# A change to a kernel

A Trainium2 kernel in raw Bass for eight cores. Each change is traced through the code before it is run; then its result is given, and at the end why.

## The inputs

From the reference program:

~~~python
kernel_name = 'mk_recurrent_d1_jaxref_2048_f9881f'
def setup_inputs(seed: int = 0):
    np.random.seed(seed)
    _w = jnp.asarray
    def _L0_attn_setup():
        import jax, jax.numpy as jnp
        import numpy as np
        H = 16
        KVH = 4
        D = 128
        HID = 2048
        EPS = 1e-06
        GROUPS = H // KVH
        def elu_plus_one(x):
            return jax.nn.elu(x) + 1.0
        def _repeat_kv(x, b, s):
            x = x.reshape(b, s, KVH, 1, D)
            x = jnp.broadcast_to(x, (b, s, KVH, GROUPS, D))
            return x.reshape(b, s, H * D)
        def _split_heads(x, b, s, nh):
            return x.reshape(b, s, nh, D).transpose(0, 2, 1, 3)
        key = jax.random.key(seed)
        ks = jax.random.split(key, 8)
        s = 0.02
        return {'hidden_states': jax.random.normal(ks[0], (2, 4096, HID), jnp.float32), 'Wq': jax.random.normal(ks[1], (H * D, HID), jnp.float32) * s, 'bq': jnp.zeros((H * D,), jnp.float32), 'Wk': jax.random.normal(ks[2], (KVH * D, HID), jnp.float32) * s, 'bk': jnp.zeros((KVH * D,), jnp.float32), 'Wv': jax.random.normal(ks[3], (KVH * D, HID), jnp.float32) * s, 'bv': jnp.zeros((KVH * D,), jnp.float32), 'Wo': jax.random.normal(ks[4], (HID, H * D), jnp.float32) * s}
    _L0_attn_in = _L0_attn_setup()
    def _L0_ffn_setup():
        import jax, jax.numpy as jnp
        import numpy as np
        @jax.custom_vjp
        def ste_sign(x):
            return jnp.sign(x)
        def _ste_fwd(x):
            return (jnp.sign(x), None)
        def _ste_bwd(_, g):
            return (g,)
        ste_sign.defvjp(_ste_fwd, _ste_bwd)
        D_MODEL = 2048
        D_HIDDEN = 8192
        key = jax.random.key(seed)
        k_x, k_up, k_dn = jax.random.split(key, 3)
        x = jax.random.normal(k_x, (2, 2048, D_MODEL), dtype=jnp.float32)
        up_weight = jax.random.normal(k_up, (D_HIDDEN, D_MODEL), dtype=jnp.float32) * 0.02
        down_weight = jax.random.normal(k_dn, (D_MODEL, D_HIDDEN), dtype=jnp.float32) * 0.02
        up_scale = jnp.ones((D_HIDDEN,), dtype=jnp.float32)
        down_scale = jnp.ones((D_MODEL,), dtype=jnp.float32)
        output_scale = jnp.ones((1,), dtype=jnp.float32)
        return {'x': x, 'up_weight': up_weight, 'down_weight': down_weight, 'up_scale': up_scale, 'down_scale': down_scale, 'output_scale': output_scale}
    _L0_ffn_in = _L0_ffn_setup()
    _d = {
        "L0_attn_hidden_states": _L0_attn_in["hidden_states"],
        "L0_attn_Wq": _L0_attn_in["Wq"],
        "L0_attn_bq": _L0_attn_in["bq"],
        "L0_attn_Wk": _L0_attn_in["Wk"],
        "L0_attn_bk": _L0_attn_in["bk"],
        "L0_attn_Wv": _L0_attn_in["Wv"],
        "L0_attn_bv": _L0_attn_in["bv"],
        "L0_attn_Wo": _L0_attn_in["Wo"],
        "L0_ffn_up_weight": _L0_ffn_in["up_weight"],
        "L0_ffn_down_weight": _L0_ffn_in["down_weight"],
        "L0_ffn_up_scale": _L0_ffn_in["up_scale"],
        "L0_ffn_down_scale": _L0_ffn_in["down_scale"],
        "L0_ffn_output_scale": _L0_ffn_in["output_scale"],
    }
    _x0 = _d["L0_attn_hidden_states"]
    _d["L0_attn_hidden_states"] = jax.random.normal(jax.random.fold_in(jax.random.key(seed), 1), (4, 4096, 2048), dtype=_x0.dtype)
    del _x0
    return _d
~~~

## The kernel

This version passes the check below. Parts that the changes do not touch are left out, as marked.

~~~python
import numpy as np
from contextlib import ExitStack
import concourse.bass as bass
import concourse.mybir as mybir
from concourse.bass_utils import run_bass_kernel_spmd
F32 = mybir.dt.float32
BF16 = mybir.dt.bfloat16
FP8 = mybir.dt.float8e4
AF = mybir.ActivationFunctionType
ALU = mybir.AluOpType
B, S, DM, H, KVH, DH = 4, 4096, 2048, 16, 4, 8192
KD = KVH * 128
# ... lines 13 to 15 left out
T = S // 2
NSUB = S // 128
NOWN = T // 128
NG = DM // 512
KB = 1024
NQ = H // 2
# ... lines 22 to 28 stand in the diff
W1 = dict(p1="a11", p2="a12", p3="s4", p4="a22", p5="s1", p6="s2", p7="s3")
X1 = dict(p1="b11", p2="b21", p3="b22", p4="t4", p5="t1", p6="t2", p7="t3")
# ... lines 31 to 43 stand in the diff
def build():
    nc = bass.Bass("TRN2", target_bir_lowering=False)
# ... lines 46 to 50 left out
    wo_pre = ext("wo_pre", [4, 128, 8 * 1024])
    up_pre = ext("up_pre", [HC, 128, DM])
    dn_pre = ext("dn_pre", [NJ, 128, 4 * 1024])
# ... lines 54 to 62 left out
    aS = ext("aS", [14, 128, 8 * 512], "Internal", BF16)
    hS = ext("hS", [4, 14, 128, 8 * 512], "Internal", BF16)
    wS = ext("wS", [4, 7, 128, 8 * 1024], "Internal", FP8)
    sS = ext("sS", [T // 128, NG, 128, 512], "Internal", BF16)
    with ExitStack() as top:
        def sem(name):
            return top.enter_context(nc.semaphore(name))
# ... lines 70 to 88 left out
        r0 = sb("r0", [128, 7 * 16 * KB // 2], BF16)
        r1 = sb("r1", [128, 92 * KB // 2], BF16)
        def part(slab, kb0, nbytes, dt):
            b0 = int(kb0 * KB)
            piece = slab[:, b0 // 2:(b0 + nbytes) // 2]
            return piece if dt == BF16 else piece.bitcast(dt)
# ... lines 95 to 105 left out
        bk_bc = part(r1, 88, 2 * KB, F32)
        bv_bc = part(r1, 90, 2 * KB, F32)
        BUNPOS = dict(a11=0, a12=1, a21=2, s1=2, a22=3, s2=4, s3=5, s4=6)
        def bun(g, name):
# ... lines 110 to 120 stand in the diff
        hst_blocks = part(r1, 59, 4 * KB, BF16)
        hst_sums = part(r1, 63, 8 * KB, BF16)
        a11 = [part(r1, 71, 2 * KB, BF16), part(r1, 89, 2 * KB, BF16)]
        c_s1 = part(r1, 73, 4 * KB, F32)
# ... lines 125 to 129 left out
        rec = [part(r1, 38 + 2 * i, 2 * KB, F32) for i in range(2)]
        e_q = part(r1, 85, 4 * KB, F32)
        hr = [part(r1, k, 8 * KB, BF16) for k in (28, 0, 42, 14)]
        acc1 = ([part(r0, 96 + 2 * i, 2 * KB, F32) for i in range(8)] +
# ... lines 134 to 142 stand in the diff
               [part(r1, 81 + 2 * i, 2 * KB, F32) for i in range(4)])
        x_ld = [part(r0, 88 + 2 * i, 2 * KB, F32) for i in range(4)]
        with ExitStack() as pa:
            ps_tr = [pa.enter_context(nc.psum_tensor(f"ps_tr{i}", [128, DM], BF16))
                     for i in range(2)]
            ps_k = pa.enter_context(nc.psum_tensor("ps_k", [128, 512], F32))
            ps_v = pa.enter_context(nc.psum_tensor("ps_v", [128, 512], F32))
            ps_kv = pa.enter_context(nc.psum_tensor("ps_kv", [128, KD], F32))
            ps_ks = pa.enter_context(nc.psum_tensor("ps_ks", [128, KVH], F32))
        PA = top.enter_context(nc.psum_tensor("psA", [128, 1024], F32))
        PB = top.enter_context(nc.psum_tensor("psB", [128, 1024], F32))
# ... lines 154 to 156 left out
        CHAIN = dict(p1=PA, p2=PA, p6=PB, p7=PB, p4=PB, p5=PC, p3=PC)
        BK = [PA[:, 0:512], PA[:, 512:1024], PB[:, 0:512], PB[:, 512:1024],
# ... lines 159 to 171 left out
        xn_s = sem("xn_s")
# ... lines 173 to 188 left out
        p_s = {p: sem(f"{p}_s") for p in PROD1}
# ... lines 190 to 204 left out
        rel_s = sem("rel_s")
        hsum_s = sem("hsum_s")
# ... lines 207 to 216 stand in the diff
        hused_s = sem("hused_s")
        wd_in = [sem(f"wd_in{i}") for i in range(8)]
        wused_s = sem("wused_s")
        mm2_s = sem("mm2_s")
# ... lines 221 to 227 stand in the diff
        t1_s = sem("t1_s")
        tmul_s = sem("tmul_s")
# ... lines 230 to 232 left out
        y_out = [sem(f"y_out{i}") for i in range(8)]
        def xn_dst(st):
            if st < NOWN:
                half = r0[:, (st // 8) * 16384:(st // 8 + 1) * 16384]
# ... lines 237 to 241 left out
            tile = [a11[g % 2], hst("a22"), hst("a12"), hst("a21")][r // 2]
            return tile[:, (r % 2) * 512:(r % 2 + 1) * 512]
# ... lines 244 to 258 stand in the diff
                if st == 0:
                    e.wait_ge(ident_s, 2)
                if st >= 2:
                    e.wait_ge(fm_s, st - 1)
                for dc in range(DC):
                    mm = e.transpose(ps_tr[st % 2][:, dc * 128:(dc + 1) * 128],
                                     xn_tm[st % 3][:, dc * 128:(dc + 1) * 128], ident[:])
                mm.then_inc(tr_s, 1)
            def kv_sum(st):
# ... lines 268 to 272 left out
                for kh in range(KVH):
                    first = st == 0 and kh == 0
                    final = st == NSUB - 1 and kh == KVH - 1
                    cols = slice(kh * 128, (kh + 1) * 128)
# ... lines 277 to 386 left out
            def bank_free(stage, pi, tq, b):
                k = group(stage, pi, tq)
                if k == 0:
                    if b == 0:
                        e.wait_ge(rel_s, 4 * (NU - 1) + 1)
                        e.wait_ge(attn_s, 8 * NQ)
                    elif b == 2:
                        e.wait_ge(c21_s, NPAIR)
                    elif b == 4:
                        e.wait_ge(c12_s, NPAIR)
# ... lines 397 to 413 stand in the diff
                            e.wait_ge(wo_in[WOPOS[p]], 64)
                        else:
                            e.wait_ge(wot_s, dict(p5=4, p6=8, p7=12, p4=16)[p])
                    return wo_b[WOPOS[p]]
                i = pi * 4 + kt
                if tq == 0:
                    e.wait_ge(wd_in[i % 8], 16 * (i // 8 + 1))
                return wd[i % 8]
            def bank_product(b, h, w, first, final):
                tt, piece = b // 2, b % 2
                for c in range(8):
                    mm = e.matmul(
                        BK[b],
                        hr[h % 4][:, c * 512 + tt * 128:c * 512 + (tt + 1) * 128],
                        w[:, c * 1024 + piece * 512:c * 1024 + (piece + 1) * 512],
                        start=(first and c == 0), stop=(final and c == 7))
                return mm
            for stage in range(2):
                n_kt = KT[stage]
                for k in range(14):
# ... lines 434 to 447 stand in the diff
                        e.wait_ge(h_in[h % 4], 16 * (h // 4 + 1))
                        w = second_operand(stage, pi, tq, kt)
                        for b in range(8):
                            if kt == 0:
                                bank_free(stage, pi, tq, b)
                            mm = bank_product(b, h, w, kt == 0, kt == n_kt - 1)
                            if kt == n_kt - 1:
                                mm.then_inc(mm2_s, 1)
                            elif b == 7:
                                mm.then_inc(hused_s, 1)
        def vector_program(e):
# ... lines 459 to 482 left out
            def x_sum(k):
                quarter, which = k // 4, k % 4
                cols = slice(quarter * 2048, (quarter + 1) * 2048)
                def q(name):
                    return x_block(name)[:, cols]
                if k == 0:
                    e.wait_ge(vps_s, NOWN)
# ... lines 490 to 495 stand in the diff
                    op = e.tensor_tensor(q("t1"), q("b12"), q("b11"), ALU.subtract)
                elif which == 2:
                    op = e.tensor_tensor(q("t2"), q("b22"), q("t1"), ALU.subtract)
                else:
                    op = e.tensor_tensor(q("t4"), q("b21"), q("t2"), ALU.subtract)
# ... lines 501 to 609 left out
            def attn_mult(g, r):
                n = 8 * g + r
                e.wait_ge(rec_s, n + 1)
                e.wait_ge(pm_s, n + 1)
                if r == 0 and g >= 2:
                    e.wait_ge(a11_out[g % 2], 16 * (g // 2))
                if r == 2 and g >= 1:
                    e.wait_ge(blk_out, 16 * g)
                    e.wait_ge(hsum_s, 4 * g)
                e.tensor_tensor(attn_dst(n), PM[:, :], rec[n % 2], ALU.mult).then_inc(attn_s, 1)
            w_sums(0)
            for g in range(NPAIR):
# ... lines 622 to 640 left out
                if old is not None:
                    attn_mult(old, 4)
# ... lines 643 to 652 stand in the diff
                    h_sums_first(old)
                if NQ < g < NPAIR - 1:
# ... lines 655 to 669 left out
            def wo_sum(k):
                which, cols = k // 4, slice(k % 4 * 2048, (k % 4 + 1) * 2048)
                b11, b21, b12, b22, t2, t1 = [w[:, cols] for w in wo_b]
                if which == 0:
                    if k == 0:
                        e.wait_ge(wo_in[0], 64)
                        e.wait_ge(wo_in[2], 64)
                    op = e.tensor_tensor(t1, b12, b11, ALU.subtract)
                elif which == 1:
                    if k == 4:
                        e.wait_ge(wo_in[3], 64)
                    e.wait_ge(wot_s, k - 3)
                    op = e.tensor_tensor(t2, b22, t1, ALU.subtract)
                elif which == 2:
                    op = e.tensor_tensor(b12, b22, b12, ALU.subtract)
                else:
                    if k == 12:
                        e.wait_ge(mm2_s, 8 * group(0, 2, 0))
                    e.wait_ge(wot_s, k - 7)
                    op = e.tensor_tensor(b21, b21, t2, ALU.subtract)
                op.then_inc(wot_s, 1)
            def finish(n):
                k, t = n % 4, t_g[n % 8]
# ... lines 693 to 768 stand in the diff
                e.wait_ge(aggr, st + 1)
                if st >= 4:
# ... lines 771 to 773 left out
                e.activation(rstd[sl][:], lnv[sl][:], AF.Exp, scale=-0.5).then_inc(rstd_s, 1)
            def ln_apply(st):
                e.wait_ge(negmr_s, st + 1)
                if st >= 3:
# ... lines 778 to 783 stand in the diff
            e.dma_start(bk_bc, bk_d[0:1, :].broadcast_to([128, KD])).then_inc(smalls_in, 16)
            e.dma_start(bv_bc, bv_d[0:1, :].broadcast_to([128, KD])).then_inc(smalls_in, 16)
# ... lines 786 to 790 left out
            for st in range(NSUB):
                if st + 3 < NSUB:
                    ln_rstd(st + 3)
                e.wait_ge(kneg_s, st + 1)
# ... lines 795 to 800 stand in the diff
                    e.wait_ge(sk_s, NSUB)
                elif g <= NQ:
                    e.wait_ge(sq_s, 4 * (g - 1) + 3)
                else:
                    e.wait_ge(rel_s, 4 * (g - 1 - NQ) + 3)
                e.copy(c_s1, PA[:, :]).then_inc(s1_s, 1)
            def copy_c11(g):
                e.wait_ge(p_s["p2"], g + 1)
# ... lines 809 to 822 left out
            def recip(g, r):
# ... lines 824 to 829 left out
                e.activation(rec[n % 2], rec[n % 2], AF.Exp, scale=-1.0).then_inc(rec_s, 1)
            def sign_w(g, half):
                if half == 0:
# ... lines 833 to 846 stand in the diff
                    e.wait_ge(p_s["p2"], g + 1)
                    e.wait_ge(a11_out[g % 2], 16 * (g // 2))
                    e.wait_ge(hsum_s, 4 * (g - 1))
                    op = e.activation(a11[g % 2], PA[:, :], AF.Relu, scale=usc[:, f:f + 1])
                else:
# ... lines 852 to 855 left out
                    op = e.activation(hst(["a11", "a22", "a12", "a21"][k]), CQ[k], AF.Relu,
                                      scale=usc[:, f:f + 1])
                op.then_inc(rel_s, 1)
            for g in range(NPAIR):
                old = g - 1 if 1 <= g <= NQ else None
# ... lines 861 to 871 left out
                if old is not None:
                    recip(old, 7)
                if NQ <= g + 1 < NPAIR:
                    sign_w(g + 1, 0)
                if g >= NQ:
# ... lines 877 to 884 stand in the diff
                    exp_q(g, 1)
                    recip(g, 2)
                    exp_q(g, 2)
                else:
                    relu(g, 1)
# ... lines 890 to 896 stand in the diff
                    y_out[n % 8], 16)
            for stage in range(2):
                for tq in range(2):
                    for b in range(8):
                        pos = tq * 8 + b
                        e.wait_ge(mm2_s, 8 * group(stage, 0, tq) + b + 1)
                        if stage == 0:
                            if pos == 8:
                                e.wait_ge(blk_out, 16 * NPAIR)
# ... lines 906 to 912 stand in the diff
                        e.wait_ge(tmul_s, n + 1)
                        e.activation(t_g[n % 8], t_g[n % 8], AF.Silu,
                                     scale=os_bc[:]).then_inc(silu_s, 1)
# ... lines 916 to 919 left out
        def gpsimd_program(e):
            for i in range(4):
                cols = slice(i * 4 * KD, (i + 1) * 4 * KD)
# ... lines 923 to 928 left out
            for i in range(4):
                cols = slice(i * 4 * KD, (i + 1) * 4 * KD)
                e.dma_start(wvb[:, cols], wv_cm[:, cols]).then_inc(wv_in[i], 16)
            def load_w(g):
# ... lines 933 to 940 left out
                else:
                    e.wait_ge(p_s["p3"], g - 1 if g <= NQ + 1 else g - 2)
                for half in range(2):
                    if g < NQ:
                        src = wq_pre[g + half * NQ, :, :]
                    else:
# ... lines 947 to 976 stand in the diff
                if g == NQ:
                    load_w(NQ + 1)
                elif g > NQ and g + 2 < NPAIR:
# ... lines 980 to 1012 stand in the diff
                e.dma_start(s_ld[k], sS[tok, nn, :, :]).then_inc(s_in[k], 16)
                e.dma_start(x_ld[k], x_own[tok * 128:(tok + 1) * 128, cols]).then_inc(xr_in[k], 16)
            def residual(n):
                k, t = n % 4, t_g[n % 8]
                e.wait_ge(gs_s, n + 1)
                e.wait_ge(xr_in[k], 16 * (n // 4 + 1))
                e.tensor_tensor(t, t, x_ld[k], ALU.add).then_inc(yadd_s, 1)
# ... lines 1020 to 1025 left out
        def sync_program(e):
            def x_load(st):
                sl = st % 3
                src = x_own if st < NOWN else x_oth
                rows = (st % NOWN) * 128
                if st >= 3:
# ... lines 1032 to 1037 stand in the diff
            e.wait_ge(wk_in[3], 16)
            x_load(2)
            e.wait_ge(wv_in[1], 16)
            for st in range(NSUB):
                if st == 1:
# ... lines 1043 to 1048 stand in the diff
                else:
                    i = g - NQ
                    dst = hS[i // 8, b0:b0 + nb, :, i % 8 * 512:(i % 8 + 1) * 512]
                return dst.rearrange("b p n -> p b n")
            def a11_store(g):
                if g < NQ:
                    e.wait_ge(attn_s, 8 * g + 2)
                else:
                    e.wait_ge(rel_s, 4 * (g - NQ) + 1)
                e.dma_start(act_view(g, 12, 2), a11[g % 2].rearrange(
                    "p (b n) -> p b n", b=2)).then_inc(a11_out[g % 2], 16)
            def blocks_store(g):
                if g < NQ:
                    e.wait_ge(attn_s, 8 * g + 6)
                else:
                    e.wait_ge(rel_s, 4 * (g - NQ) + 3)
                e.dma_start(act_view(g, 0, 4), hst_blocks.rearrange(
                    "p (b n) -> p b n", b=4)).then_inc(blk_out, 16)
            def sums_store(g):
# ... lines 1068 to 1078 stand in the diff
                    e.wait_ge(sum_out, 16 * NQ)
                    e.wait_ge(a11_out[0], 16 * (NQ // 2))
                    e.wait_ge(a11_out[1], 16 * (NQ // 2))
                    e.wait_ge(p_s["p3"], NPAIR - 2)
                elif h == 1:
                    e.wait_ge(p_s["p3"], NPAIR - 1)
                elif h == 2:
                    e.wait_ge(jsg_s, 2 * NJ)
                elif h == 3:
                    e.wait_ge(p_s["p3"], NPAIR)
                elif h >= 4:
                    k = h - 4
                    if k < NHO:
                        e.wait_ge(mm2_s, 8 * (k + 1))
                    else:
                        k -= NHO
                        full = k // 4
                        if k % 4 == 3:
                            e.wait_ge(mm2_s, 8 * (NHO + full + 1))
                        else:
                            e.wait_ge(hused_s, 3 * full + k % 4 + 1)
                if h == NHO:
                    e.wait_ge(blk_out, 16 * NPAIR)
                    e.wait_ge(sum_out, 16 * NPAIR)
                    e.wait_ge(a11_out[0], 16 * (NPAIR // 2))
# ... lines 1104 to 1151 stand in the diff
                k = h - NHO
                pi, tq, kt = k // 8, k // 4 % 2, k % 4
                if tq == 0 and pi + 1 < 7:
# ... lines 1155 to 1157 left out
            for k in range(8):
                e.wait_ge(y_out[k], 16 * (NE // 8))
# ... lines 1160 to 1172 left out
    wo_b = Wo.T.reshape(2, 8, 128, 2, 1024).transpose(0, 3, 2, 1, 4).reshape(2, 2, 128, 8 * 1024)
# ... lines 1174 to 1177 left out
        wo_pre=np.ascontiguousarray(
            np.stack([wo_b[0, 0], wo_b[1, 0], wo_b[0, 1], wo_b[1, 1]])),
        up_pre=np.ascontiguousarray(
            up.reshape(HC, 128, DC, 128).transpose(0, 3, 2, 1).reshape(HC, 128, DM)),
        dn_pre=np.ascontiguousarray(np.concatenate(
            [dn_b[0, :, :, 0], dn_b[1, :, :, 0], dn_b[1, :, :, 1], dn_b[0, :, :, 1]], axis=2)),
# ... lines 1184 to 1216 left out
~~~

## The check

Each version is built for the chip and then run in the instruction-level simulator with its race detector on. The run must end, and the outputs must be finite and agree with the reference within bounds. A version can fail by a data race, a semaphore race, a deadlock, NaN or inf, wrong values, a read of memory that it has not written, or a refusal by the build. The simulator fills memory that was never written with NaN and refuses most reads of bytes that still belong to an earlier tile.

## Change 1, to the kernel above

~~~diff
--- before.py
+++ after.py
@@ -22,7 +22,8 @@
 NU = HC // 2
 NPAIR = NQ + NU
 NJ = NU
-J0 = 6
+NKV = 6
+J0 = 9
 SLOT = [g % 2 if g < NQ else (g - NQ) % 3 for g in range(NPAIR)]
 LOADS = [sum(1 for k in range(g + 1) if SLOT[k] == SLOT[g]) for g in range(NPAIR)]
 PROD1 = ["p1", "p6", "p2", "p7", "p5", "p4", "p3"]
@@ -31,13 +32,18 @@
 RPOS = dict(b11=0, b21=1, b12=2, t1=2, b22=3, t2=4, t3=5, t4=6)
 NSLOT = {8: 0, 9: 1, 12: 2, 13: 3, 1: 4, 2: 5, 4: 6, 5: 7}
 MSLOT = {10: 0, 11: 1, 0: 2, 1: 3, 3: 4, 4: 5, 6: 6, 7: 7}
-PROD2 = ["p1", "p2", "p6", "p7", "p5", "p4", "p3"]
+PROD2 = [["p1", "p2", "p3", "p6", "p5", "p7", "p4"],
+         ["p1", "p2", "p6", "p7", "p5", "p4", "p3"]]
 HBLK = dict(p2=0, p4=1, p5=2, p6=3, p7=4, p3=5, p1=6)
 WBLK = dict(p1=0, p2=1, p3=2, p7=3, p5=4, p6=5, p4=6)
 WOPOS = dict(p1=0, p2=1, p3=3, p6=4, p7=2, p5=5, p4=1)
-EMIT = dict(p2=0, p5=1, p4=2, p3=3)
-SUMS = dict(p6=0, p7=1, p5=2)
+EMIT = [dict(p2=0, p5=1, p7=2, p4=3), dict(p2=0, p5=1, p4=2, p3=3)]
+LOWER = [("p7", "p4"), ("p5", "p4")]
+RIGHT = [("p5", "p7"), ("p5", "p3")]
+SUMS = [dict(p3=0, p6=1, p5=2, p7=3), dict(p6=0, p7=1, p5=2)]
 KT = [1, 4]
+LAST = [(b, kt) for b in range(2) for kt in range(3)] + [(0, 3), (1, 3)] + [
+    (b, kt) for b in range(2, 8) for kt in range(4)]
 NHO = 14
 NHD = 56
 NE = 64
@@ -110,11 +116,15 @@
             return part(r1, 14 * SLOT[g] + 2 * BUNPOS[name], 2 * KB, BF16)
         def bun_tile(g, half):
             return part(r1, 14 * SLOT[g] + 4 * half, 4 * KB, BF16)
-        jraw = part(r1, 42, 8 * KB, BF16)
         JFPOS = dict(b11=0, b21=1, b22=2, b12=3, t3=3, t1=4, t2=5, t4=6)
-        jf_all = part(r1, 50, 7 * KB, FP8)
-        def jf(name):
-            return part(r1, 50 + JFPOS[name], KB, FP8)
+        def job_raw(k, half):
+            slab, kb0 = (r0, 64 + 8 * (k % 2)) if k < NKV else (r1, 42)
+            return part(slab, kb0 + 4 * half, 4 * KB, BF16)
+        def job_sign(k, kb0, n):
+            slab, base = (r0, 96 + 8 * (k % 2)) if k < NKV else (r1, 50)
+            return part(slab, base + kb0, n * KB, FP8)
+        def jf(k, name):
+            return job_sign(k, JFPOS[name], 1)
         HPOS = dict(a21=0, a12=1, a22=2, s1=3, s2=4, s3=5, s4=6)
         def hst(name):
             return part(r1, 57 + 2 * HPOS[name], 2 * KB, BF16)
@@ -134,9 +144,9 @@
                 [part(r1, 57 + 2 * i, 2 * KB, F32) for i in range(8)])
         acc3 = [part(r1, k, 2 * KB, F32)
                 for k in (8, 10, 12, 22, 24, 26, 36, 38, 40, 50, 52, 54, 73, 75, 77, 79)]
-        s_st = [part(r1, 85 + i, KB, BF16) for i in range(4)]
+        s_st = [part(r1, 81 + i, KB, BF16) for i in range(8)]
         wo_b = [part(r0, 16 * i, 16 * KB, BF16) for i in range(6)]
-        wd = [part(r0, k, 8 * KB, FP8) for k in (0, 8, 16, 24, 32, 40, 64, 72)]
+        wd = [part(r0, k, 8 * KB, FP8) for k in (0, 8, 64, 72, 32, 40, 16, 24)]
         dsb = part(r0, 48, 8 * KB, F32)
         s_ld = [part(r0, 56 + i, KB, BF16) for i in range(4)]
         t_g = ([part(r0, 80 + 2 * i, 2 * KB, F32) for i in range(4)] +
@@ -207,10 +217,10 @@
         a11_out = [sem(f"a11_out{i}") for i in range(2)]
         blk_out = sem("blk_out")
         sum_out = sem("sum_out")
-        j_in = sem("j_in")
+        j_in = [sem(f"j_in{i}") for i in range(2)]
         jsg_s = sem("jsg_s")
         jt_s = sem("jt_s")
-        j_out = sem("j_out")
+        j_out = [sem(f"j_out{i}") for i in range(2)]
         wo_in = [sem(f"wo_in{i}") for i in range(4)]
         wot_s = sem("wot_s")
         h_in = [sem(f"h_in{i}") for i in range(4)]
@@ -221,7 +231,7 @@
         eva_s = sem("eva_s")
         evd_s = sem("evd_s")
         se_s = sem("se_s")
-        s_out = [sem(f"s_out{i}") for i in range(4)]
+        s_out = [sem(f"s_out{i}") for i in range(8)]
         dsb_in = sem("dsb_in")
         s_in = [sem(f"s_in{i}") for i in range(4)]
         xr_in = [sem(f"xr_in{i}") for i in range(4)]
@@ -244,15 +254,18 @@
         def attn_head(n):
             g, r = n // 8, n % 8
             return g + NQ if r // 2 in (1, 2) else g
+        def job_of(g):
+            return g - J0 + NKV if J0 <= g < J0 + NJ - NKV else None
         def group(stage, pi, tq):
             return stage * 14 + pi * 2 + tq
         def sums_before(stage, p, tq):
-            return ((stage * 3 + SUMS[p]) * 2 + tq) * 8
-        def emission(p, pos):
+            return ((stage * len(SUMS[0]) + SUMS[stage][p]) * 2 + tq) * 8
+        def emission(stage, n):
+            p = [q for q in EMIT[stage] if EMIT[stage][q] == n // 16][0]
+            pos = n % 16
             tq, tt, piece = pos // 8, pos % 8 // 2, pos % 2
-            tok = tq * 4 + tt + (8 if p in ("p5", "p4") else 0)
-            n = piece + (2 if p in ("p5", "p3") else 0)
-            return tok, n
+            tok = tq * 4 + tt + (8 if p in LOWER[stage] else 0)
+            return tok, piece + (2 if p in RIGHT[stage] else 0)
         def tensor_program(e):
             def transposes(st):
                 e.wait_ge(xn_s, st + 1)
@@ -397,17 +410,17 @@
                     return
                 before = k - 1
                 bs, bp, bt = before // 14, before % 14 // 2, before % 2
-                name = PROD2[bp]
+                name = PROD2[bs][bp]
                 if name == "p1":
                     e.wait_ge(eva_s, (bs * 2 + bt) * 8 + b + 1)
-                elif name in SUMS:
+                elif name in SUMS[bs]:
                     e.wait_ge(evd_s, sums_before(bs, name, bt) + b + 1)
                 elif bs == 0:
-                    e.wait_ge(se_s, EMIT[name] * 16 + bt * 8 + b + 1)
-                else:
-                    e.wait_ge(t1_s, EMIT[name] * 16 + bt * 8 + b + 1)
+                    e.wait_ge(se_s, EMIT[0][name] * 16 + bt * 8 + b + 1)
+                else:
+                    e.wait_ge(t1_s, EMIT[1][name] * 16 + bt * 8 + b + 1)
             def second_operand(stage, pi, tq, kt):
-                p = PROD2[pi]
+                p = PROD2[stage][pi]
                 if stage == 0:
                     if tq == 0:
                         if p in ("p1", "p2", "p3"):
@@ -434,14 +447,15 @@
                     pi, tq = k // 2, k % 2
                     h0 = k * n_kt + stage * NHO
                     if stage == 1 and k == 13:
-                        for b in range(8):
-                            bank_free(stage, pi, tq, b)
-                            for kt in range(n_kt):
-                                if b == 0:
-                                    e.wait_ge(h_in[(h0 + kt) % 4], 16 * ((h0 + kt) // 4 + 1))
-                                w = second_operand(stage, pi, tq, kt)
-                                mm = bank_product(b, h0 + kt, w, kt == 0, kt == n_kt - 1)
-                            mm.then_inc(mm2_s, 1)
+                        for b, kt in LAST:
+                            if kt == 0:
+                                bank_free(stage, pi, tq, b)
+                            if b == 0:
+                                e.wait_ge(h_in[(h0 + kt) % 4], 16 * ((h0 + kt) // 4 + 1))
+                            w = second_operand(stage, pi, tq, kt)
+                            mm = bank_product(b, h0 + kt, w, kt == 0, kt == n_kt - 1)
+                            if kt == n_kt - 1:
+                                mm.then_inc(mm2_s, 1)
                         continue
                     for kt in range(n_kt):
                         h = h0 + kt
@@ -490,6 +504,11 @@
                     e.wait_ge(fm_s, NOWN)
                 else:
                     e.wait_ge(xs_s, k)
+                if k == 2:
+                    e.wait_ge(jsg_s, 2 * NKV)
+                elif k == 3:
+                    for i in range(2):
+                        e.wait_ge(j_out[i], 16 * (NKV // 2))
                 if which == 0:
                     op = e.tensor_tensor(q("t3"), q("b22"), q("b12"), ALU.subtract)
                 elif which == 1:
@@ -643,10 +662,10 @@
                     attn_mult(old, 5)
                 if g < NQ - 1:
                     w_sums(g + 1)
+                if old is not None:
+                    attn_mult(old, 6)
                 if g < NQ:
                     sq(g, 0)
-                if old is not None:
-                    attn_mult(old, 6)
                 u3(g)
                 if old is not None:
                     attn_mult(old, 7)
@@ -693,76 +712,97 @@
                 e.wait_ge(silu_s, n + 1)
                 e.wait_ge(s_in[k], 16 * (n // 4 + 1))
                 e.tensor_tensor(t, t, s_ld[k], ALU.mult).then_inc(gs_s, 1)
-            def emit(stage, p, pos, bank, acc):
-                n = EMIT[p] * 16 + pos
-                k = n % 4
-                if stage == 0:
-                    if n >= 4:
-                        e.wait_ge(s_out[k], 16 * (n // 4))
-                    e.tensor_tensor(s_st[k], bank, acc, ALU.add).then_inc(se_s, 1)
-                else:
-                    if n == 0:
-                        for i in range(4):
-                            e.wait_ge(s_out[i], 16 * (NE // 4))
-                    if n >= 8:
-                        e.wait_ge(y_out[n % 8], 16 * (n // 8))
-                    e.tensor_tensor(t_g[n % 8], bank, acc, ALU.add).then_inc(t1_s, 1)
+            def emit_s(p, pos, bank, acc):
+                n = EMIT[0][p] * 16 + pos
+                k = n % 8
+                if n >= 8:
+                    e.wait_ge(s_out[k], 16 * (n // 8))
+                e.tensor_tensor(s_st[k], bank, acc, ALU.add).then_inc(se_s, 1)
+            def emit_t(p, pos, bank, acc):
+                n = EMIT[1][p] * 16 + pos
+                if n == 0:
+                    for i in range(8):
+                        e.wait_ge(s_out[i], 16 * (NE // 8))
+                if n >= 8:
+                    e.wait_ge(y_out[n % 8], 16 * (n // 8))
+                e.tensor_tensor(t_g[n % 8], bank, acc, ALU.add).then_inc(t1_s, 1)
             def scale(p, pos):
-                n = EMIT[p] * 16 + pos
-                tok, nn = emission(p, pos)
+                n = EMIT[1][p] * 16 + pos
+                tok, nn = emission(1, n)
                 if n == 0:
                     e.wait_ge(dsb_in, 16)
                 e.wait_ge(t1_s, n + 1)
                 e.tensor_tensor(t_g[n % 8], t_g[n % 8], dsb[:, nn * 512:(nn + 1) * 512],
                                 ALU.mult).then_inc(tmul_s, 1)
-            for stage in range(2):
-                for pi, p in enumerate(PROD2):
-                    for tq in range(2):
-                        if p == "p1":
-                            continue
-                        for b in range(8):
-                            pos = tq * 8 + b
-                            done = 8 * group(stage, pi, tq) + b + 1
-                            e.wait_ge(mm2_s, done)
-                            bank = BK[b]
-                            if p == "p2":
-                                e.wait_ge(eva_s, stage * 16 + pos + 1)
-                                if stage == 0 and pos == 0:
-                                    e.wait_ge(a11_out[0], 16 * (NPAIR // 2))
-                                    e.wait_ge(a11_out[1], 16 * (NPAIR // 2))
-                                emit(stage, p, pos, bank, acc1[pos])
-                            elif p == "p6":
-                                e.tensor_tensor(acc1[pos], bank, acc1[pos],
-                                                ALU.add).then_inc(evd_s, 1)
-                            elif p == "p7":
-                                if stage == 0 and pos == 0:
-                                    e.wait_ge(rel_s, 4 * NU)
-                                    e.wait_ge(j_out, 16 * NJ)
-                                e.tensor_tensor(acc3[pos], bank, acc1[pos],
-                                                ALU.add).then_inc(evd_s, 1)
-                            elif p == "p5":
-                                emit(stage, p, pos, bank, acc3[pos])
-                                e.tensor_tensor(acc1[pos], bank, acc1[pos],
-                                                ALU.add).then_inc(evd_s, 1)
-                            elif p == "p4":
-                                emit(stage, p, pos, bank, acc3[pos])
-                            else:
-                                emit(stage, p, pos, bank, acc1[pos])
-                            if stage == 0:
-                                if p == "p2" and tq == 0 and b >= 4:
-                                    wo_sum(b - 4)
-                                elif p == "p2" and tq == 1 and 2 <= b < 6:
-                                    wo_sum(b + 2)
-                                elif p == "p6" and tq == 0 and b >= 4:
-                                    wo_sum(4 + b)
-                                elif p == "p6" and tq == 1 and b >= 4:
-                                    wo_sum(8 + b)
-                            elif p in EMIT:
-                                scale(p, pos)
-                                if pos >= 1:
-                                    finish(EMIT[p] * 16 + pos - 1)
-                    if stage == 1 and p in EMIT:
-                        finish(EMIT[p] * 16 + 15)
+            for pi, p in enumerate(PROD2[0]):
+                for pos in range(16):
+                    if p == "p1":
+                        continue
+                    tq, b = pos // 8, pos % 8
+                    bank = BK[b]
+                    e.wait_ge(mm2_s, 8 * group(0, pi, tq) + b + 1)
+                    if p == "p2":
+                        e.wait_ge(eva_s, pos + 1)
+                        if pos == 0:
+                            e.wait_ge(rel_s, 4 * NU)
+                            e.wait_ge(a11_out[0], 16 * (NPAIR // 2))
+                            e.wait_ge(a11_out[1], 16 * (NPAIR // 2))
+                        emit_s(p, pos, bank, acc1[pos])
+                    elif p == "p3":
+                        if pos == 0:
+                            e.wait_ge(j_out[0], 16 * (NJ // 2))
+                            e.wait_ge(j_out[1], 16 * (NJ // 2))
+                        e.tensor_tensor(acc3[pos], bank, acc1[pos], ALU.add).then_inc(evd_s, 1)
+                    elif p == "p6":
+                        e.wait_ge(evd_s, sums_before(0, "p3", 0) + pos + 1)
+                        e.tensor_tensor(acc3[pos], bank, acc3[pos], ALU.add)
+                        e.tensor_tensor(acc1[pos], bank, acc1[pos], ALU.add).then_inc(evd_s, 1)
+                    elif p == "p5":
+                        e.wait_ge(evd_s, sums_before(0, "p6", 0) + pos + 1)
+                        emit_s(p, pos, bank, acc3[pos])
+                        e.wait_ge(se_s, EMIT[0]["p5"] * 16 + pos + 1)
+                        e.tensor_tensor(acc3[pos], bank, acc1[pos], ALU.add).then_inc(evd_s, 1)
+                    elif p == "p7":
+                        e.wait_ge(evd_s, sums_before(0, "p5", 0) + pos + 1)
+                        emit_s(p, pos, bank, acc3[pos])
+                        e.tensor_tensor(acc1[pos], bank, acc1[pos], ALU.add).then_inc(evd_s, 1)
+                    else:
+                        e.wait_ge(evd_s, sums_before(0, "p7", 0) + pos + 1)
+                        emit_s(p, pos, bank, acc1[pos])
+                    if b >= 4:
+                        if p == "p2" and tq == 1:
+                            wo_sum(b - 4)
+                        elif p == "p3":
+                            wo_sum(4 * tq + b)
+                        elif p == "p6" and tq == 0:
+                            wo_sum(8 + b)
+            for pi, p in enumerate(PROD2[1]):
+                for pos in range(16):
+                    if p == "p1":
+                        continue
+                    tq, b = pos // 8, pos % 8
+                    bank = BK[b]
+                    e.wait_ge(mm2_s, 8 * group(1, pi, tq) + b + 1)
+                    if p == "p2":
+                        e.wait_ge(eva_s, 16 + pos + 1)
+                        emit_t(p, pos, bank, acc1[pos])
+                    elif p == "p6":
+                        e.tensor_tensor(acc1[pos], bank, acc1[pos], ALU.add).then_inc(evd_s, 1)
+                    elif p == "p7":
+                        e.tensor_tensor(acc3[pos], bank, acc1[pos], ALU.add).then_inc(evd_s, 1)
+                    elif p == "p5":
+                        emit_t(p, pos, bank, acc3[pos])
+                        e.tensor_tensor(acc1[pos], bank, acc1[pos], ALU.add).then_inc(evd_s, 1)
+                    elif p == "p4":
+                        emit_t(p, pos, bank, acc3[pos])
+                    else:
+                        emit_t(p, pos, bank, acc1[pos])
+                    if p in EMIT[1]:
+                        scale(p, pos)
+                        if pos >= 1:
+                            finish(EMIT[1][p] * 16 + pos - 1)
+                if p in EMIT[1]:
+                    finish(EMIT[1][p] * 16 + 15)
         def scalar_program(e):
             def ln_rstd(st):
                 sl = st % 4
@@ -778,6 +818,15 @@
                     e.wait_ge(tr_s, st - 2)
                 e.activation(xn_tm[st % 3], x_t[st % 3], AF.Identity,
                              scale=rstd[st % 4][:], bias=negmr[st % 4][:]).then_inc(xn_s, 1)
+            def sign_job(k, half):
+                if half == 0:
+                    e.wait_ge(j_in[k % 2], 32 * (k // 2 + 1))
+                    if k >= NKV:
+                        e.wait_ge(j_out[(k - 1) % 2], 16 * ((k - 1) // 2 + 1))
+                    elif k >= 2:
+                        e.wait_ge(j_out[k % 2], 16 * (k // 2))
+                e.activation(job_sign(k, 2 * half, 2), job_raw(k, half), AF.Sign,
+                             saturate=False).then_inc(jsg_s, 1)
             e.dma_start(bq_t[:], bq_d[:, :]).then_inc(smalls_in, 16)
             e.dma_start(usc[:], us_d[:, :]).then_inc(smalls_in, 16)
             e.dma_start(os_bc[:], os_d[0:1, :].broadcast_to([128, 1])).then_inc(smalls_in, 16)
@@ -795,6 +844,8 @@
                 e.activation(ke[st % 2], ke[st % 2], AF.Exp).then_inc(ke_s, 1)
                 if st + 3 < NSUB:
                     ln_apply(st + 3)
+                if 2 <= st < 2 + 2 * NKV:
+                    sign_job((st - 2) // 2, st % 2)
             def copy_s1(g):
                 e.wait_ge(p_s["p1"], g + 1)
                 if g == 0:
@@ -833,14 +884,6 @@
                     e.wait_ge(w_in[SLOT[g]], 32 * LOADS[g])
                 tile = bun_tile(g, half)
                 e.sign(tile, tile).then_inc(sgn_s, 1)
-            def sign_job(k):
-                e.wait_ge(j_in, 32 * (k + 1))
-                if k >= 1:
-                    e.wait_ge(j_out, 16 * k)
-                for half in range(2):
-                    e.activation(part(r1, 50 + 2 * half, 2 * KB, FP8),
-                                 jraw[:, half * 2048:(half + 1) * 2048], AF.Sign,
-                                 saturate=False).then_inc(jsg_s, 1)
             def relu(g, k):
                 f = g - NQ + (NU if k in (1, 2) else 0)
                 if k == 0:
@@ -877,8 +920,9 @@
                     relu(g, 0)
                 if NQ <= g + 1 < NPAIR:
                     sign_w(g + 1, 1)
-                if J0 + 1 <= g <= J0 + NJ:
-                    sign_job(g - 1 - J0)
+                if job_of(g - 1) is not None:
+                    sign_job(job_of(g - 1), 0)
+                    sign_job(job_of(g - 1), 1)
                 if g < NQ:
                     recip(g, 0)
                     recip(g, 1)
@@ -890,7 +934,7 @@
                     relu(g, 2)
                     relu(g, 3)
             def y_store(n):
-                tok, nn = emission([q for q in EMIT if EMIT[q] == n // 16][0], n % 16)
+                tok, nn = emission(1, n)
                 cols = slice(nn * 512, (nn + 1) * 512)
                 e.wait_ge(yadd_s, n + 1)
                 e.dma_start(y_d[tok * 128:(tok + 1) * 128, cols], t_g[n % 8]).then_inc(
@@ -906,7 +950,7 @@
                                 e.wait_ge(sum_out, 16 * NPAIR)
                                 e.wait_ge(a11_out[0], 16 * (NPAIR // 2))
                         else:
-                            e.wait_ge(se_s, EMIT["p3"] * 16 + pos + 1)
+                            e.wait_ge(se_s, EMIT[0]["p4"] * 16 + pos + 1)
                         e.copy(acc1[pos], BK[b]).then_inc(eva_s, 1)
                 if stage == 1:
                     for n in range(NE):
@@ -947,30 +991,33 @@
                         src = up_pre[g - NQ + half * NU, :, :]
                     e.dma_start(bun_tile(g, half), src).then_inc(w_in[SLOT[g]], 16)
             def load_job(k):
-                if k == 0:
+                if k < NKV:
+                    e.wait_ge(xn_s, 3 + 2 * k)
+                    if k >= 2:
+                        e.wait_ge(jsg_s, 2 * (k - 1))
+                elif k == NKV:
                     e.wait_ge(vps_s, NSUB)
                 else:
                     e.wait_ge(jsg_s, 2 * k)
                 for half in range(2):
                     cols = slice(half * 2048, (half + 1) * 2048)
-                    e.dma_start(jraw[:, cols], dn_pre[k, :, cols]).then_inc(j_in, 16)
+                    e.dma_start(job_raw(k, half), dn_pre[k, :, cols]).then_inc(j_in[k % 2], 16)
             def job_sum(k, i):
                 if i == 0:
                     e.wait_ge(jsg_s, 2 * (k + 1))
-                    op = e.tensor_tensor(jf("t1"), jf("b12"), jf("b11"), ALU.subtract,
-                                         saturate=False)
                 else:
                     e.wait_ge(jt_s, 4 * k + i)
-                    if i == 1:
-                        op = e.tensor_tensor(jf("t2"), jf("b22"), jf("t1"), ALU.subtract,
-                                         saturate=False)
-                    elif i == 2:
-                        op = e.tensor_tensor(jf("t4"), jf("b21"), jf("t2"), ALU.subtract,
-                                         saturate=False)
-                    else:
-                        op = e.tensor_tensor(jf("t3"), jf("b22"), jf("b12"), ALU.subtract,
-                                         saturate=False)
-                op.then_inc(jt_s, 1)
+                out, one, two = [("t1", "b12", "b11"), ("t2", "b22", "t1"),
+                                 ("t4", "b21", "t2"), ("t3", "b22", "b12")][i]
+                e.tensor_tensor(jf(k, out), jf(k, one), jf(k, two), ALU.subtract,
+                                saturate=False).then_inc(jt_s, 1)
+            for k in range(NKV):
+                load_job(k)
+                if k >= 1:
+                    for i in range(4):
+                        job_sum(k - 1, i)
+            for i in range(4):
+                job_sum(NKV - 1, i)
             load_w(0)
             load_w(1)
             for g in range(NPAIR):
@@ -980,33 +1027,30 @@
                     load_w(g + 2)
                 elif 1 <= g < NQ:
                     load_w(g + 1)
-                if J0 + 2 <= g <= J0 + NJ + 1:
-                    job_sum(g - 2 - J0, 3)
-                if J0 <= g < J0 + NJ:
-                    load_job(g - J0)
-                if J0 + 1 <= g <= J0 + NJ:
-                    job_sum(g - 1 - J0, 0)
-                    job_sum(g - 1 - J0, 1)
-                    job_sum(g - 1 - J0, 2)
+                if job_of(g - 2) is not None:
+                    job_sum(job_of(g - 2), 3)
+                if job_of(g) is not None:
+                    load_job(job_of(g))
+                if job_of(g - 1) is not None:
+                    for i in range(3):
+                        job_sum(job_of(g - 1), i)
                 if g == NQ:
                     load_w(NQ + 2)
-            for i, blk in enumerate((0, 1, 2, 3)):
-                if i == 0:
-                    e.wait_ge(p_s["p1"], NPAIR)
-                elif i == 1:
-                    e.wait_ge(p_s["p3"], NPAIR)
-                else:
-                    e.wait_ge(mm2_s, 8 * (i - 1))
+            for blk in (0, 1, 3, 2):
+                if blk == 2:
+                    e.wait_ge(mm2_s, 8)
+                else:
+                    e.wait_ge(p_s[{0: "p1", 1: "p2", 3: "p3"}[blk]], NPAIR)
                 for k in range(4):
                     cols = slice(k * 2048, (k + 1) * 2048)
-                    e.dma_start(wo_b[blk][:, cols], wo_pre[i, :, cols]).then_inc(wo_in[i], 16)
+                    e.dma_start(wo_b[blk][:, cols], wo_pre[blk, :, cols]).then_inc(wo_in[blk], 16)
             e.wait_ge(mm2_s, 8 * NHO)
             e.dma_start(dsb, ds_d[0:1, :].broadcast_to([128, DM])).then_inc(dsb_in, 16)
-            for k in range(4):
-                e.wait_ge(s_out[k], 16 * (NE // 4))
+            for k in range(8):
+                e.wait_ge(s_out[k], 16 * (NE // 8))
             def gate_loads(n):
                 k = n % 4
-                tok, nn = emission([q for q in EMIT if EMIT[q] == n // 16][0], n % 16)
+                tok, nn = emission(1, n)
                 cols = slice(nn * 512, (nn + 1) * 512)
                 if n >= 4:
                     e.wait_ge(yadd_s, n - 3)
@@ -1032,6 +1076,11 @@
                     e.wait_ge(xn_s, st - 2)
                     e.wait_ge(aggr, st - 2)
                 e.dma_start(x_t[sl], src[rows:rows + 128, :]).then_inc(x_in[sl], 16)
+            def job_store(k):
+                e.wait_ge(jt_s, 4 * (k + 1))
+                dst = wS[k // 8, :, :, k % 8 * 1024:(k % 8 + 1) * 1024]
+                e.dma_start(dst.rearrange("b p n -> p b n"), job_sign(k, 0, 7).rearrange(
+                    "p (b n) -> p b n", b=7)).then_inc(j_out[k % 2], 16)
             x_load(0)
             e.wait_ge(wk_in[1], 16)
             x_load(1)
@@ -1043,6 +1092,8 @@
                     e.wait_ge(wv_in[3], 16)
                 if st + 3 < NSUB:
                     x_load(st + 3)
+                if 9 <= st < 9 + 2 * NKV and st % 2:
+                    job_store((st - 9) // 2)
             def act_view(g, b0, nb):
                 if g < NQ:
                     dst = aS[b0:b0 + nb, :, g * 512:(g + 1) * 512]
@@ -1068,11 +1119,6 @@
                 e.wait_ge(hsum_s, 4 * (g + 1))
                 e.dma_start(act_view(g, 4, 8), hst_sums.rearrange(
                     "p (b n) -> p b n", b=8)).then_inc(sum_out, 16)
-            def job_store(k):
-                e.wait_ge(jt_s, 4 * (k + 1))
-                dst = wS[k // 8, :, :, k % 8 * 1024:(k % 8 + 1) * 1024]
-                e.dma_start(dst.rearrange("b p n -> p b n"), jf_all.rearrange(
-                    "p (b n) -> p b n", b=7)).then_inc(j_out, 16)
             def h_load(h):
                 if h == 0:
                     e.wait_ge(blk_out, 16 * NQ)
@@ -1104,48 +1150,49 @@
                     e.wait_ge(a11_out[1], 16 * (NPAIR // 2))
                 if h < NHO:
                     pi, tq = h // 2, h % 2
-                    src = aS[HBLK[PROD2[pi]] * 2 + tq, :, :]
+                    src = aS[HBLK[PROD2[0][pi]] * 2 + tq, :, :]
                 else:
                     k = h - NHO
                     pi, tq, kt = k // 8, k // 4 % 2, k % 4
-                    src = hS[kt, HBLK[PROD2[pi]] * 2 + tq, :, :]
+                    src = hS[kt, HBLK[PROD2[1][pi]] * 2 + tq, :, :]
                 e.dma_start(hr[h % 4], src).then_inc(h_in[h % 4], 16)
             for g in range(NPAIR):
-                if J0 + 2 <= g <= J0 + NJ + 1:
-                    job_store(g - 2 - J0)
+                if job_of(g - 2) is not None:
+                    job_store(job_of(g - 2))
                 if g >= 1:
                     blocks_store(g - 1)
+                    if g == NPAIR - 1:
+                        h_load(1)
                     sums_store(g - 1)
-                if g == NPAIR - 1:
+                a11_store(g)
+                if g == NPAIR - 2:
                     h_load(0)
-                a11_store(g)
-                if g == NPAIR - 1:
-                    h_load(1)
+                    h_load(2)
             blocks_store(NPAIR - 1)
             sums_store(NPAIR - 1)
-            h_load(2)
             h_load(3)
             def wd_load(i):
                 pi, kt = i // 4, i % 4
                 if i == 0:
-                    e.wait_ge(j_out, 16 * NJ)
-                    e.wait_ge(mm2_s, 8 * group(0, 6, 0))
-                if pi >= 2:
+                    e.wait_ge(j_out[0], 16 * (NJ // 2))
+                    e.wait_ge(j_out[1], 16 * (NJ // 2))
+                    e.wait_ge(mm2_s, 8 * group(0, 4, 0))
+                    e.wait_ge(wot_s, 16)
+                if pi >= 1:
                     e.wait_ge(mm2_s, 8 * group(1, pi - 1, 0))
-                e.dma_start(wd[i % 8], wS[kt, WBLK[PROD2[pi]], :, :]).then_inc(wd_in[i % 8], 16)
+                e.dma_start(wd[i % 8], wS[kt, WBLK[PROD2[1][pi]], :, :]).then_inc(wd_in[i % 8], 16)
             def s_store(n):
-                p = [q for q in EMIT if EMIT[q] == n // 16][0]
-                tok, nn = emission(p, n % 16)
+                tok, nn = emission(0, n)
                 e.wait_ge(se_s, n + 1)
-                e.dma_start(sS[tok, nn, :, :], s_st[n % 4]).then_inc(s_out[n % 4], 16)
-            for pi, p in enumerate(PROD2):
+                e.dma_start(sS[tok, nn, :, :], s_st[n % 8]).then_inc(s_out[n % 8], 16)
+            for pi, p in enumerate(PROD2[0]):
                 for tq in range(2):
                     h = pi * 2 + tq
-                    if p in EMIT:
+                    if p in EMIT[0]:
                         for b in range(8):
-                            s_store(EMIT[p] * 16 + tq * 8 + b)
+                            s_store(EMIT[0][p] * 16 + tq * 8 + b)
                     h_load(h + 4)
-                if p == "p4":
+                if p == "p7":
                     for i in range(4):
                         wd_load(i)
             for h in range(NHO, NHO + NHD):
~~~

### Trace

1. Hunks in order.
 - J0 becomes 9 and NKV = 6 is new; the stage tables PROD2, EMIT, LOWER, RIGHT, SUMS split per stage; LAST is new.
 - `job_raw`/`job_sign`: jobs 0..5 at r0 64–80 and 96–111 KB, the rest at r1 42–57.
 - `s_st` grows to eight at r1 81–89; `wd` is reordered; `j_in`, `j_out` become pairs and `s_out` eight.
 - The helpers, `bank_free` and the last PE group change.
 - `x_sum` gains waits; `attn_mult(old, 6)` moves ahead of `sq(g, 0)`.
 - Stage 0 vector code is rewritten; `sign_job` enters the KV loop; gpsimd jobs and Wo loads are reordered.
 - Sync gains early `job_store` and early `h_load`, and `wd_load` waits change.

2. Constants: HC = 64 gives NU = NJ = 32 and NPAIR = 40. `job_of` gives jobs 6..31 at g = 9..34; with 0..5 in KV that is 32. The last sign is at g = 35, the last store at g = 36.

3. Is the stage 0 algebra right in the order p1, p2, p3, p6, p5, p7, p4?
 - p2 emits p1+p2, top left.
 - p3: acc3 = p1+p3. p6: acc3 = p1+p3+p6, acc1 = p1+p6.
 - p5 emits p1+p3+p6+p5, top right (RIGHT only), then acc3 = p1+p6+p5.
 - p7 emits p1+p6+p5+p7, lower right, listed in both tables; acc1 = p1+p6+p7.
 - p4 emits acc1+p4 with `b21 - t2`, lower left.
 All four are the Winograd blocks, and each goes to its own quadrant.

4. Counters. `evd_s` in stage 0 rises p3, p6, p5, p7, 64 in all, matching SUMS[0]; stage 1 starts at `stage * len(SUMS[0])`, 4·16 = 64. `se_s` rises p2, p5, p7, p4, matching EMIT[0]. For p5 and p7 `bank_free` waits on `evd_s`, incremented by the second reader of the bank. In p6 the acc3 write carries no increment; the next op on the same queue does, and the Trainium skill (PSUM page) calls VectorE strict FIFO. p5 waits on that increment before reading acc3, and waits on `se_s` before overwriting it. Stage 1 `acc1` copies wait on p4's emission, the last reader.

5. Wo operands. `wo_sum(0..3)` runs at p2 tq 1, 4..7 and 8..11 in p3, 12..15 at p6 tq 0. PE needs 8 for p6 (end of p3 tq 0), 4 for p5, 12 for p7, 16 for p4: each is produced earlier. `wo_sum(12)` waits `mm2_s` 32, after p2's groups 2 and 3, so raw b21 is free. Block loads: r0 0–16 held b11 (last p1), 16–32 b21 (last p2), 48–64 b22 (last p3), 32–48 t1 (p5, before mm2 8). The waits match these readers.

6. `wd` overwrite. `wd_load(0..3)` writes r0 0–16 and 64–80, slots b11 and t2. `mm2_s` 64 finishes groups 0..7, covering p1 and p6; `wot_s` 16 ends vector reads of both. `wd_load(4..7)` writes 32–48 and 16–32, read by p7 and p4; it now waits `mm2_s` 8·14 = 112. Loads 8..11 wait 8·16 = 128, after both p1 groups. Sync reaches `wd_load(0)` after p7's stores, when all its conditions are already due.

7. Can KV jobs deadlock? `sign_job(2, 0)` at st = 6 waits `j_out[0]` 16; job 0 is stored by sync at st = 9, behind `x_load(12)`, which needs `xn_s` 10 and `aggr` 10. Scalar has issued `ln_apply(9)` earlier in st = 6, so xn_s reaches 10. Job 4 at st = 10 needs job 2's store at sync st = 13 behind `x_load(16)`, xn_s 14, met by `ln_apply(13)`. Job 5 at st = 12 needs job 3's store at st = 15, xn_s 16, met by `ln_apply(15)`. gpsimd's `load_job(k)` needs xn_s 3+2k, while 6+2k is reached before its sign; `job_sum(k-1)` comes after it. It is tight but acyclic.

8. KV memory. Raw tiles lie in x-block t2 and signs in t4. Own x fills r0 0–64. `x_sum(2)` writes t2 after `jsg_s` 12; `x_sum(3)` writes t4 after `j_out` 48 on both, three jobs each. Any other tenants of 64–112 in KV would stand in lines left out; apart from these job waits, `x_sum` writes there on waits of only NOWN, which is no sign of a longer-lived tenant. Job 5's store sits behind `x_load(22)`, needing aggr 20; where `x_sum(3)` falls in the vector loop is left out, though it cannot start before sub-tile 15 is done. This stays as residual risk.

9. Job buffers. `load_job(k)` for 2 ≤ k < 6 waits `jsg_s` 2(k-1), so raw k-2 is read and `j_in[k%2]` is settled. Job 6 follows `job_sum(5)` and `vps_s` NSUB; later jobs wait 2k. Signs from job 6 on wait for store k-1: job 7 needs `j_out[0]` 64, which only full completion of 0, 2, 4, 6 reaches. FP8 tiles are written by scalar before gpsimd reads them; t3 overwrites b12 last.

10. Early h loads. Slots: g = 37 uses 2, g = 38 uses 0, g = 39 uses 1. `h_load(0)` at 28 KB waits p3 38, after g = 37. `h_load(2)` at 42 KB waits jsg 64, reached about g = 35. `h_load(1)` waits p3 39; the sync instructions behind it are `sums_store(38)` and later, while the printed relu(38) waits need only stores for 37 and before. The aS blocks were stored for g < 8. No cycle appears.

11. `s_st` at 81–89 and acc3. p2 pos 0 waits all relu and both a11 stores; acc3 at 50–56 waits `j_out` 256 each at p3 pos 0. hr tiles 0–8, 14–22, 28–36, 42–50 miss acc3. The slot ring waits `s_out[k]` 16·(n//8), and stage 1 waits 128 on all eight before reusing 81–89 for `t_g`.

12. LAST has 6+2+24 = 32 entries; bank 0 then bank 1 finish at kt 3, so `mm2_s` still counts in bank order. The two interleaved accumulations use different banks, so one `first_mm` does not clear the other. h waits occur on b = 0 before bank 1 reads each tile.

13. `attn_mult(old, 6)` before `sq(g, 0)`: it needs `rec_s` and `pm_s` for r = 6 of `old`. The PE and scalar neighbours are left out; printed lines show no need of `sq(g, 0)` before r = 6 of `old`, since C11 sits in PA while p7 goes to PB.

14. The riskiest new access is `x_sum(3)` writing t4 over the KV job signs, closed by `e.wait_ge(j_out[i], 16 * (NKV // 2))`. The remaining risk is a cycle or tenant in lines left out. No printed line leads to a failure, so a pass is expected.

Verdict before the run: it passes the check (chance of passing: 77 in 100).

### Result

The version passed the check. It also gave the right result on a Trainium2 chip.

## Why change 1 passed

A near version failed with a data race:

~~~text
RaceCondition: Single-core race (core 0)
WRITE(r0) without proper synchronization with prior op READ(r0) which is PE instruction #7185, but this WRITE is only synchronized with PE instructions through #7168. The current op is SDMA packets on HWDGE queue of SP (qSPDynamicHW) engines 0,1,2,3,4,5,6,7,8,9,10,11,12,13,14,15 (#250 on engine 0).
Prior Instruction I-8167 :  PE Matmult out=[dt.float32@psB_set:[[1024, 128], [1, 512]]] in=[dt.bfloat16@r0_set+8192:[[57344, 128], [1, 512]], dt.bfloat16@r1_set+14464:[[47104, 128], [1, 128]]] start_tensor_calc=True stop_tensor_calc=False tile_size=(128, 128) tile_position=(0, 0) 
[cut]
~~~

From that version to this one:

~~~diff
--- before.py
+++ after.py
@@ -147,5 +147,5 @@
         s_st = [part(r1, 81 + i, KB, BF16) for i in range(8)]
         wo_b = [part(r0, 16 * i, 16 * KB, BF16) for i in range(6)]
-        wd = [part(r0, k, 8 * KB, FP8) for k in (0, 8, 16, 24, 32, 40, 64, 72)]
+        wd = [part(r0, k, 8 * KB, FP8) for k in (0, 8, 64, 72, 32, 40, 16, 24)]
         dsb = part(r0, 48, 8 * KB, F32)
         s_ld = [part(r0, 56 + i, KB, BF16) for i in range(4)]
@@ -1177,6 +1177,7 @@
                     e.wait_ge(j_out[0], 16 * (NJ // 2))
                     e.wait_ge(j_out[1], 16 * (NJ // 2))
-                    e.wait_ge(mm2_s, 8 * group(0, 6, 0))
-                if pi >= 2:
+                    e.wait_ge(mm2_s, 8 * group(0, 4, 0))
+                    e.wait_ge(wot_s, 16)
+                if pi >= 1:
                     e.wait_ge(mm2_s, 8 * group(1, pi - 1, 0))
                 e.dma_start(wd[i % 8], wS[kt, WBLK[PROD2[1][pi]], :, :]).then_inc(wd_in[i % 8], 16)
~~~

The place where it could most easily break is `wd_load`, which overwrites Wo operands at the end of stage 0. Stage 0 now ends with p4, and `WOPOS` puts its operand in `wo_b[1]`, r0 16–32 KB.

The near version's first four loads went to 0, 8, 16 and 24 KB after `e.wait_ge(mm2_s, 8 * group(0, 6, 0))`, which is 96 and covers groups 0 to 11 only. Group 12, p4, was still reading.

Its message fits. The stationary operand r1_set+14464, in elements, is `hr[0]`, tt 1. The moving operand r0_set+8192 is `wo_b[1]`. psB at 0 is bank 2. PE #7185 is 17 past #7168, so it is likely bank 2's first matmul of group 12, against load 2 at 16 KB.

In the kernel before the change p3 came last, from 48–64 KB, and 96 had ended p4.

Now the first four loads take 0, 8, 64 and 72, operands that p1 and p6 finish by mm2_s 64; `e.wait_ge(wot_s, 16)` ends the vector reads. Loads 4 to 7, at 32, 40, 16 and 24, wait through `if pi >= 1:` for 8·14 = 112, after p4. The deciding rule is from the code: where nothing else orders it, a load must wait for a count that covers the last reader of its bytes.

The trace in hindsight. The forecast was right. Step 6 decided it: 64 covers groups 0 to 7, 112 covers groups 0 to 13, and the slots named are those of `wo_b[0]`, `wo_b[4]`, `wo_b[2]` and `wo_b[1]`. 

Step 14 put the greatest risk at the KV job signs; the near run shows that the `wd` overwrite broke first.

Steps 8, 10 and 13 rested partly on left-out lines: other tenants of 64–112 KB, the rest of `relu`, and the neighbours of the moved multiply. The pass settles those for the simulator, and the correct chip output agrees without proving each ordering. Step 4 leans on VectorE's FIFO queue for the uncounted acc3 write.

To carry over. When a product order changes, find the new last reader of each operand buffer and check that every later DMA into those bytes waits for that product's count, not for the count that ended the old order.
